# A change to a kernel

A Trainium2 kernel in raw Bass. Each change is traced through the code before it is run; then its result is given, and at the end why.

## The inputs

The reference program's inputs, by name, type and shape:

~~~text
x: float32 [6250, 256]
src: int32 [100000]
dst: int32 [100000]
L0_gnn_W1: float32 [256, 512]
L0_gnn_b1: float32 [512]
L0_gnn_W2: float32 [512, 256]
L0_gnn_b2: float32 [256]
L0_ffn_Wr: float32 [256, 8]
L0_ffn_br: float32 [8]
L0_ffn_W1: float32 [8, 256, 256]
L0_ffn_b1: float32 [8, 256]
L0_ffn_g1: float32 [8, 256]
L0_ffn_be1: float32 [8, 256]
L0_ffn_m1: float32 [8, 256]
L0_ffn_v1: float32 [8, 256]
L0_ffn_W2: float32 [8, 256, 256]
L0_ffn_b2: float32 [8, 256]
L0_ffn_g2: float32 [8, 256]
L0_ffn_be2: float32 [8, 256]
L0_ffn_m2: float32 [8, 256]
L0_ffn_v2: float32 [8, 256]
L0_ffn_Wo: float32 [8, 256, 256]
L0_ffn_bo: float32 [8, 256]
~~~

## The kernel

This version passes the check below. Parts that the changes do not touch are left out, as marked.

~~~python
import itertools
from contextlib import ExitStack
import concourse.bass as bass
from concourse import mybir
F32 = mybir.dt.float32
F16 = mybir.dt.float16
I32 = mybir.dt.int32
ALU = mybir.AluOpType
ACT = mybir.ActivationFunctionType
AX = mybir.AxisListType
ENG = mybir.EngineType
P = 128
N = 6250
D = 256
KD = D // P
HID = 512
KH = HID // P
E_EDGES = 100000
EX = 8
BINS = -(-N // P)
LAST = N - (BINS - 1) * P
NPAD = BINS * P
EP, EF = 125, 800
# ... lines 24 to 59 stand in the diff
                places[PLACES[min(n, 5)][i % 5]].append(done + i)
# ... lines 61 to 73 stand in the diff
def halves_of(x):
    return nhalf(x // EX)
def bins_of(g, half):
    return range(2 * half, min(2 * half + 2, GS[g]))
# ... lines 78 to 90 stand in the diff
MASK = (1 << BITS) - 1
KEYBASE = 0x20000000
# ... lines 93 to 97 left out
def build(nc, x, src, dst, gW1, gb1, gW2, gb2, Wr, br, bn, W1, W2, Wo, bo, out):
    xn_dram = nc.dram_tensor("xn_hilo", (NPAD, 2 * D), F16, kind="Internal").ap()
    x_dram = nc.dram_tensor("x_whole_bins", (NPAD, D), F32, kind="Internal").ap()
    with ExitStack() as ctx:
# ... lines 102 to 108 left out
        accf = acc[:].rearrange("p b d -> p (b d)")
        wsp = [sb(f"wsplit{l}", [P, EX, KD, 2, D], F16) for l in range(3)]
        wrs = sb("wrs", [P, KD, 2, EX], F16)
        gbuf = sb("gbuf", [P, SLOTS, 2 * D], F16)
        onehot = sb("onehot", [P, SLOTS, P], F16)
# ... lines 114 to 117 left out
        bofs = sb("bofs", [1, CHUNKS, RW], I32)
# ... lines 119 to 128 left out
        xt = sb("xt", [P, 2, GT, D], F32)
# ... lines 130 to 134 left out
        h2 = sb("h2", [P, 2, 2, KD, GT * P], F16)
# ... lines 136 to 177 left out
        sm = sb("sm", [BINS, 16], F32)
        smi = sb("smi", [BINS, 8], I32)
# ... lines 180 to 182 left out
        bbc = sb("bbc", [BINS, P], F32)
        dbc = sb("dbc", [BINS, P], F32)
# ... lines 185 to 189 left out
        nst = onehot[:].rearrange("p e n -> p (e n)")[:, 0:4 * 2 * D].rearrange("p (s d) -> p s d", s=4)
        dsg = hs[:].rearrange("p a d -> p (a d)")[:, 0:7 * P].rearrange("p (j q) -> p j q", q=P)
        keyf = [zz[:, i].rearrange("p h n -> p (h n)") for i in range(2)]
        keyi = [k.bitcast(I32) for k in keyf]
        edges = h1[:].rearrange("p a b k n -> p (a b k n)").bitcast(I32)[:, 0:2 * EF].rearrange("p (s n) -> p s n", s=2)
# ... lines 195 to 205 stand in the diff
        srcs = yt32[:, 1024:1024 + NENT]
        h132 = h1[:].rearrange("p a b k n -> p (a b k n)").bitcast(F32)
        Pm = [h132[:, i * NENT:i * NENT + 2 * RE] for i in range(2)]
        PmA = junk[:].bitcast(F32)[:, 0:NBLK * SLOTS]
        xt32 = xt[:].rearrange("p a t d -> p (a t d)")
# ... lines 211 to 217 left out
        PA = ps("PA", [P, 2, 512])
        PB = ps("PB", [P, 2, 512])
# ... lines 220 to 226 stand in the diff
            "edges_in", "x_in", "gnnw_in", "small_in", "consts", "keys", "sorted_step", "turned", "diag",
            "srcf_ready", "counted", "xT_done", "xT_sb", "x_summed", "sum_done", "nmean_ready", "x_squared", "var_ready", "xsd_ready",
            "xrs_ready", "x_stored", "proj_done", "acc_set", "xnhi_ready", "xnd_done", "wd_done", "xnlo_ready", "wlo_dve", "nst_stored0", "nst_stored1",
            "nst_stored2", "nst_stored3", "whi_ready", "wlo_ready",
            "prep_pe", "prep_dve", "prep_act", "firsts", "first_ready", "prep_own", "bn_sqrt", "sched_dve", "sched_pe", "b12_ready",
            "oh_ready", "select", "own", "nmr_ready", "max_ready", "bo_split", "ent_done", "acc_done",
# ... lines 233 to 237 left out
        gat = [sem(f"gathered{i}") for i in range(SLOTS)]
        plan = entry_plan()
        users = bank_users(plan)
        place_of = {u: i for i, u in enumerate(users)}
        third = {}
        for st in range(EX * G):
# ... lines 244 to 277 left out
        def place_by_pe(n):
            return sum(by_pe(i) for i in range(n + 1))
        def place_by_dve(n):
            return n + 1 - place_by_pe(n)
        def rest(n):
            i = place_by_pe(n) - 1
# ... lines 284 to 290 stand in the diff
        NW = 3 * EX + 1
        def piece(n):
# ... lines 293 to 298 left out
        def _(sp):
# ... lines 300 to 324 left out
            def load_weights(pieces):
                for n in pieces:
                    w, width, _, _ = piece(n)
# ... lines 328 to 330 left out
                    elif place(n) >= 4 and old is None:
                        sp.wait_ge(s["sched_pe"], 6 + NBLK)
# ... lines 333 to 352 left out
            def load_x(g):
                _, b = nc.values_load_multi_w_load_instructions(
                    ordi[0:1, FIRST[g]:FIRST[g + 1]], engines=[ENG.SP], min_val=0, max_val=BINS - 1,
                    skip_runtime_bounds_check_because=IN_RANGE)
                for i in range(GS[g]):
                    sp.dma_start(xt[:, g % 2, i, :], x_dram[bass.ds(b[i] * P, P), :]).then_inc(s[f"xt_in{g % 2}"], 16)
            def store(g):
                _, b = nc.values_load_multi_w_load_instructions(
                    ordi[0:1, FIRST[g]:FIRST[g + 1]], engines=[ENG.SP], min_val=0, max_val=BINS - 1,
                    skip_runtime_bounds_check_because=IN_RANGE)
                sp.wait_ge(s["y3_added"], all_thirds(EX * g + EX - 1))
                for i in range(GS[g]):
                    sp.dma_start(out[bass.ds(b[i] * P, P), :], xt[:, g % 2, i, :]).then_inc(s[f"out{g % 2}"], 16)
# ... lines 366 to 376 left out
        def _(pool):
            c = [0]
            def step(ins):
                c[0] += 1
                ins.then_inc(s["consts"], 1)
            pool.memset(acc[:, BINS - 1, :], 0.0).then_inc(s["mem0"], 1)
            step(pool.memset(ident[:], 0.0))
            step(pool.iota(pidx[:], pattern=[[0, 1]], base=0, channel_multiplier=1))
            step(pool.iota(iri[:], pattern=[[1, P]], base=0, channel_multiplier=0))
            step(pool.iota(pcoli[:], pattern=[[1, NBLK]], base=0, channel_multiplier=NBLK))
            step(pool.memset(ones[:], 1.0))
            step(pool.memset(epsln[:], EPS_LN))
# ... lines 389 to 405 stand in the diff
            step(pool.memset(negd[:], -1.0 / D))
            step(pool.tensor_scalar(cmat[:], ident[:], -1.0 / D, None, ALU.add))
            split = [0]
            def bias(ins):
                split[0] += 1
                ins.then_inc(s["bo_split"], 1)
# ... lines 412 to 424 left out
            for k in range(NENT):
                if k == TK_SLOT or k == SLOTS:
                    pool.wait_ge(s["ord_ready"], 1)
                if k >= SLOTS and k % 2 == 0:
                    pool.wait_ge(s["ent_done"], k // 2 - RING + 1)
                pool.indirect_dma_start(gbuf[:, k % SLOTS, :], None, xn_dram,
                                        bass.IndirectOffsetOnAxis(dsti[:, k:k + 1], 0)).then_inc(gat[k % SLOTS], 16)
        @block.scalar
        def _(act):
# ... lines 434 to 448 left out
            def prep(ins):
                ins.then_inc(s["prep_act"], 1)
# ... lines 451 to 472 left out
            def weight_high(n):
                _, width, hi, _ = piece(n)
                act.wait_ge(wst_in[place(n)], 16 * uses(n))
                nc.scalar.activation(hi, stage(n)[:, :, 0:width], ACT.Copy, scale=WS).then_inc(s["whi_ready"], 1)
            def weight_low(n):
                _, width, _, lo = piece(n)
# ... lines 479 to 491 left out
            nc.scalar.activation(nmean[:, 0:2 * XHALF], PL[:, 0, 0:2 * XHALF], ACT.Copy).then_inc(s["nmean_ready"], 1)
# ... lines 493 to 502 left out
            nc.scalar.activation(b12[:], PL[:, 0, :], ACT.Copy).then_inc(s["b12_ready"], 1)
# ... lines 504 to 548 left out
            def deviation(g):
                act.wait_ge(s["var_ready"], g + 1)
                nc.scalar.activation(sd[:, 0:GS[g]], mv[:, 0:GS[g], 1], ACT.Sqrt, bias=epsln[:]).then_inc(s["sd_ready"], 1)
# ... lines 552 to 584 left out
            def weights_T(g):
                act.wait_ge(s["wT_done"], g + 1)
                nc.scalar.activation(wT[:, 0:GS[g] * P], PQ[0:3 * EX, 0:GS[g] * P], ACT.Copy).then_inc(s["wT_sb"], 1)
# ... lines 588 to 635 left out
        def _(dve):
# ... lines 637 to 639 left out
            def partition_signs():
                dve.wait_ge(s["consts"], 2)
                V.tensor_scalar(gray[:, 0:1], pidx[:], 1, None, ALU.logical_shift_right).then_inc(s["diag"], 1)
# ... lines 643 to 650 left out
                V.tensor_scalar(sgn[:], gray[:, 2:10], -2.0, 1.0, ALU.mult, ALU.add).then_inc(s["diag"], 1)
                dve.wait_ge(s["diag"], 11)
                dve.wait_ge(s["consts"], 11)
                for j in range(7):
                    V.tensor_scalar(dsg[:, j, :], ident[:], sgn[:, 1 + j:2 + j], None, ALU.mult).then_inc(s["diag"], 1)
# ... lines 656 to 664 left out
            def batch_norm():
                np_ = [0]
                def own(ins, wait=True):
                    np_[0] += 1
                    ins.then_inc(s["prep_own"], 1)
# ... lines 670 to 679 left out
                for l in range(2):
                    V.tensor_tensor(prw[:, l, 3, :], prw[:, l, 3, :], prm[:, 5 * l + 2, :], ALU.add).then_inc(s["prep_dve"], 1)
# ... lines 682 to 700 left out
            def schedule():
                nS = [0]
                def st(ins, wait=True):
                    nS[0] += 1
                    ins.then_inc(s["sched_dve"], 1)
                    if wait:
# ... lines 707 to 716 stand in the diff
                st(V.tensor_tensor(sm[:, 3:4], sm[:, 2:3], sm[:, 1:2], ALU.subtract))
                st(V.scalar_tensor_tensor(out=sm[:, 5:6], in0=sm[:, 3:4], scalar=64.0, in1=bcol[0:BINS, :],
                                          op0=ALU.mult, op1=ALU.add))
                st(V.tensor_scalar(mb[:], ones[0:BINS, 0:BINS], sm[:, 5:6], None, ALU.mult))
                assert nS[0] == SCHED_B
                yield
                dve.wait_ge(s["sched_pe"], 2)
                st(V.tensor_scalar(Lm[:], PL[0:BINS, 0, 0:BINS], sm[:, 5:6], None, ALU.is_gt))
                yield
                dve.wait_ge(s["sched_pe"], 3)
                st(V.tensor_copy(sm[:, 6:8], PL[0:BINS, 1, 0:2]))
                st(V.tensor_tensor(sm[:, 8:9], sm[:, 6:7], sm[:, 3:4], ALU.add), False)
                st(V.tensor_tensor(sm[:, 9:10], sm[:, 1:2], sm[:, 6:7], ALU.subtract), False)
# ... lines 730 to 748 stand in the diff
                st(V.tensor_copy(ordi[0:1, 0:BINS], PL[0:1, 0, 0:BINS]))
                V.tensor_tensor(PmA.rearrange("p (b n) -> p b n", n=SLOTS),
                                tk[:, 0:SLOTS].unsqueeze(1).broadcast_to([P, NBLK, SLOTS]),
                                pcol[:].unsqueeze(2).broadcast_to([P, NBLK, SLOTS]),
# ... lines 753 to 764 left out
            for level in range(1, 11):
                m = 1 << level
                width = -(-EF // m) * m
                if level == 10:
                    V.tensor_scalar(keyf[1 - cur[0]], keyf[cur[0]], sgn[:, 0:1], None, ALU.mult).then_inc(s["sorted_step"], 1)
# ... lines 770 to 781 left out
            for j in range(1, 8):
# ... lines 783 to 808 left out
                V.tensor_copy(khalf[:], PB[:, 0, :]).then_inc(s["sorted_step"], 1)
                cnt_[0] += 1
                dve.wait_ge(s["sorted_step"], cnt_[0])
# ... lines 812 to 818 stand in the diff
                        halves(keyf[cur[0]], keyf[1 - cur[0]], SW, 1 << d, False)
                    cur[0] = 1 - cur[0]
# ... lines 821 to 828 left out
            turn_at.append(cnt_[0])
            assert cur[0] == SORTED_IN
# ... lines 831 to 838 stand in the diff
            dve.wait_ge(s["sched_pe"], 6)
            V.tensor_copy(pat[:, 0:SLOTS], PL[:, 1, 0:SLOTS]).then_inc(s["firsts"], 1)
            dve.wait_ge(s["firsts"], 2)
            V.tensor_scalar(dsti[:, 0:SLOTS], pati[:, 0:SLOTS], MASK, None, ALU.bitwise_and).then_inc(s["firsts"], 1)
            dve.wait_ge(s["firsts"], 3)
            V.tensor_scalar(dsti[:, 0:SLOTS], dsti[:, 0:SLOTS], N - 1, None, ALU.min).then_inc(s["first_ready"], 1)
            first_columns = slice(0, SLOTS)
            V.tensor_scalar(srcs[:, first_columns].bitcast(I32), pati[:, first_columns], BITS, MASK,
                            ALU.logical_shift_right, ALU.bitwise_and).then_inc(s["firsts"], 1)
            dve.wait_ge(s["firsts"], 4)
            V.tensor_copy(srcs[:, first_columns], srcs[:, first_columns].bitcast(I32)).then_inc(s["firsts"], 1)
            dve.wait_ge(s["firsts"], 5)
            V.scalar_tensor_tensor(out=srel[:, first_columns], in0=bk[:, first_columns], scalar=-float(P),
                                   in1=srcs[:, first_columns], op0=ALU.mult, op1=ALU.add).then_inc(s["firsts"], 1)
            for blk in range(2, NBLK):
                dve.wait_ge(s["sched_pe"], 6 + blk - 1)
                V.tensor_scalar(Pm[blk % 2], tk[:, SLOTS:], pcol[:, blk:blk + 1], None,
                                ALU.is_equal).then_inc(s["select"], 1)
                if blk == 3:
# ... lines 858 to 865 stand in the diff
            dve.wait_ge(s["select"], NBLK + 2)
            V.tensor_scalar(dsti[:, SLOTS:], pati[:, SLOTS:], MASK, None, ALU.bitwise_and).then_inc(s["select"], 1)
            dve.wait_ge(s["select"], NBLK + 3)
            V.tensor_scalar(dsti[:, SLOTS:], dsti[:, SLOTS:], N - 1, None, ALU.min).then_inc(s["ord_ready"], 1)
            def other_rows():
                V.tensor_scalar(srcs[:, SLOTS:].bitcast(I32), pati[:, SLOTS:], BITS, MASK, ALU.logical_shift_right,
                                ALU.bitwise_and).then_inc(s["select"], 1)
                dve.wait_ge(s["select"], NBLK + 4)
                V.tensor_copy(srcs[:, SLOTS:], srcs[:, SLOTS:].bitcast(I32)).then_inc(s["select"], 1)
                dve.wait_ge(s["select"], NBLK + 5)
                V.scalar_tensor_tensor(out=srel[:, SLOTS:], in0=bk[:, SLOTS:], scalar=-float(P), in1=srcs[:, SLOTS:],
                                       op0=ALU.mult, op1=ALU.add).then_inc(s["select"], 1)
                dve.wait_ge(s["select"], NBLK + 6)
            regs = [None]
            def load_bins(c):
                _, regs[0] = nc.values_load_multi_w_load_instructions(
# ... lines 882 to 899 stand in the diff
                ins.then_inc(s["own"], 1)
                count[0] = count[0] + 1
                if wait:
                    dve.wait_ge(s["own"], count[0])
            def x_and_bias(g, half):
                n, par = len(bins_of(g, half)), g % 2
                if half == 0:
                    dve.wait_ge(s[f"xt_in{par}"], loads_upto(g))
                to = xt[:, par, 2 * half:2 * half + n, :]
                V.tensor_tensor(to, to, b12[:].unsqueeze(1).broadcast_to([P, n, D]), ALU.add).then_inc(s["xb_ready"], 1)
            def rows_add(g, half):
                first, n = FIRST[g] + 2 * half, len(bins_of(g, half))
# ... lines 912 to 918 stand in the diff
                    ins = V.tensor_tensor(to, to, accf[:, bass.ds(b[i] * D, D)], ALU.add)
                ins.then_inc(s["x2_ready"], 1)
            def statistics(g, half):
                dve.wait_ge(s["x2_ready"], halves_upto(g, half))
                for i in bins_of(g, half):
                    own(V.bn_stats(stat[:, i, :], xt[:, g % 2, i, :]), i == GS[g] - 1)
# ... lines 925 to 927 left out
                for i in range(GS[g]):
                    ins = V.bn_aggr(mv[:, i, :], stat[:, i, :])
                ins.then_inc(s["var_ready"], 1)
            def shift(g):
                T = GS[g]
                dve.wait_ge(s["sd_ready"], g + 1)
                own(V.reciprocal(rstd[:, 0:T], sd[:, 0:T]))
                V.scalar_tensor_tensor(out=nmr[:, 0:T], in0=mv[:, 0:T, 0], scalar=-1.0, in1=rstd[:, 0:T],
                                       op0=ALU.mult, op1=ALU.mult).then_inc(s["nmr_ready"], 1)
            def y_low(g, half):
                w = len(bins_of(g, half)) * P
                at_ = slice(2 * half * P, 2 * half * P + w)
# ... lines 940 to 942 left out
            def maxima(g):
                T = GS[g]
# ... lines 945 to 949 left out
                V.tensor_scalar(nmx[:, 0:T], mx[:, 0:T], -1.0, None, ALU.mult).then_inc(s["max_ready"], 1)
            def router(g):
                T = GS[g]
                dve.wait_ge(s["ex_ready"], FIRST[g + 1])
# ... lines 954 to 956 left out
            def router_parts(g):
                T = GS[g]
# ... lines 959 to 966 left out
            def biases(g, half):
                n, par = len(bins_of(g, half)), g % 2
                dve.wait_ge(s["bo_done"], halves_upto(g, half))
                dve.wait_ge(s["y3_added"], third[EX * g, half])
                to = xt[:, par, 2 * half:2 * half + n, :].rearrange("p t d -> p (t d)")
                V.tensor_tensor(to, to, PQ[:, 0:n * D], ALU.add).then_inc(s["bo_added"], 1)
# ... lines 973 to 982 left out
            def weigh(x, half):
                g, e = divmod(x, EX)
                T, par = GS[g], g % 2
                if half >= halves_of(x):
                    return
                dve.wait_ge(s["l3_done"], third[x, half])
# ... lines 989 to 991 left out
                    dve.wait_ge(s["own"], own_at[g])
# ... lines 993 to 999 stand in the diff
            def weight_low(n):
                _, width, hi, lo = piece(n)
                dve.wait_ge(s["whi_ready"], n + 1)
                V.scalar_tensor_tensor(out=lo, in0=stage(n)[:, :, 0:width], scalar=WS, in1=hi, op0=ALU.mult,
                                       op1=ALU.subtract).then_inc(s["wlo_dve"], 1)
# ... lines 1005 to 1012 stand in the diff
                        onehots(RING + q)
                if p < len(by_dve):
                    weight_low(by_dve[p])
                if p == PRO_AT["bias"]:
                    for half in range(nhalf(0)):
                        x_and_bias(0, half)
                if p == PRO_AT["rows"]:
                    for half in range(nhalf(0)):
                        rows_add(0, half)
                        statistics(0, half)
                if p == PRO_AT["shift"]:
                    shift(0)
# ... lines 1025 to 1031 stand in the diff
            for x in range(EX * G):
                g, e = divmod(x, EX)
# ... lines 1034 to 1040 stand in the diff
                    y_low(g + 1, 0)
                if after and e == 7:
                    maxima(g + 1)
# ... lines 1044 to 1050 stand in the diff
                    shift(g + 1)
                if after and e == BIAS_AT:
                    x_and_bias(g + 1, 0)
# ... lines 1054 to 1060 stand in the diff
                    statistics(g + 1, 0)
# ... lines 1062 to 1068 stand in the diff
                    y_low(g + 1, 1)
                if e == 0:
# ... lines 1071 to 1074 left out
                if two and e == BIAS_AT:
                    x_and_bias(g + 1, 1)
# ... lines 1077 to 1083 stand in the diff
            for half in range(2):
                weigh(EX * G - 1, half)
        @block.tensor
        def _(pe):
            T_ = nc.tensor
            pa, pb = [x_[:].rearrange("p a n -> p (a n)") for x_ in (PA, PB)]
# ... lines 1090 to 1107 left out
            def prep():
# ... lines 1109 to 1123 left out
                T_.matmul(PL[:, 1, 0:EX], ones[0:1, :], br1[:], start=True, stop=True).then_inc(s["prep_pe"], 1)
# ... lines 1125 to 1169 left out
            def weights_rest(pieces):
                for n in pieces:
                    _, width, hi, _ = piece(n)
# ... lines 1173 to 1176 left out
                    T_.matmul(rest(n)[:, :, 0:width], nid[:], hi, start=False, stop=True).then_inc(s["wd_done"], 1)
# ... lines 1178 to 1189 left out
            for j in range(1, 8):
# ... lines 1191 to 1202 left out
                if j == 5:
                    pe.wait_ge(s["sched_dve"], SCHED_B)
                    T_.matmul(PL[0:BINS, 0, 0:BINS], mb[:], ident[0:BINS, 0:BINS], start=True,
                              stop=True).then_inc(s["sched_pe"], 1)
                rows_rest(XN_AT.get((j, "A"), ()))
# ... lines 1208 to 1224 stand in the diff
                    pe.wait_ge(s["sorted_step"], at(next(turn)))
                    for b in range(4 * hf, 4 * hf + 4):
                        last = T_.transpose(pb[:, b * P:(b + 1) * P], keyf[cur][:, b * P:(b + 1) * P], ident[:])
# ... lines 1228 to 1237 left out
                if j == 4:
# ... lines 1239 to 1241 left out
                    T_.matmul(PL[0:BINS, 0, 1:2], cnt[:, 1:BINS + 1], ones[:, 0:1], start=True,
                              stop=True).then_inc(s["sched_pe"], 1)
                if j == 5:
                    pe.wait_ge(s["sched_dve"], SCHED_B + 1)
                    T_.matmul(PL[0:BINS, 1, 0:2], Lm[:], sm[:, 3:5], start=True, stop=True).then_inc(s["sched_pe"], 1)
                rows_rest(XN_AT.get((j, "B"), ()))
            in_pairs = [n for n in range(NW) if by_pe(n)]
# ... lines 1249 to 1255 stand in the diff
                                 PmA[:, blk * SLOTS:(blk + 1) * SLOTS], start=i == 0, stop=i == NBLK - 1)
            last.then_inc(s["sched_pe"], 1)
            for blk in range(NBLK):
                pe.wait_ge(s["select"], blk + 1)
                for i in range(2):
# ... lines 1261 to 1287 stand in the diff
                if g and not half:
                    pe.wait_ge(s["bo_added"], halves_upto(g, -1))
# ... lines 1290 to 1292 left out
                for i in bins_of(g, half):
# ... lines 1294 to 1332 left out
            def L2(x, h):
# ... lines 1334 to 1341 left out
                for k in range(KD):
                    for wp, yp in PASSES:
                        last = T_.matmul(PB[:, h, 0:w], wsp[1][:, e, k, wp, h * P:(h + 1) * P],
                                         h1[:, e % 2, yp, k, 0:w], start=n == 0, stop=n == 5)
                        n += 1
                last.then_inc(s["l2_done"], 1)
            def L3(x, half):
                g, e = divmod(x, EX)
                if half >= halves_of(x):
# ... lines 1351 to 1372 stand in the diff
            L1(0, 0)
            L1(0, 1)
            for x in range(EX * G):
                g, e = divmod(x, EX)
                after = g + 1 < G
# ... lines 1378 to 1412 left out
            for half in range(2):
# ... lines 1414 to 1420 stand in the diff
W_SORT = 4
# ... lines 1422 to 1424 left out
SCHED_B = 11
SCHED_M = SCHED_B + 9
SCHED_T = SCHED_M + 5
# ... lines 1428 to 1432 left out
def shares(table):
    at, first = {}, 0
# ... lines 1435 to 1437 left out
    return at, first
XN_AT, xn_all = shares([(3, "A", 1), (3, "B", 4), (4, "A", 1), (4, "B", 4), (5, "A", 2), (5, "B", 3),
                        (6, "A", 1), (6, "S", 2), (6, "B", 4), (7, "A", 3)])
assert xn_all == TWOS
WARM_GAP = 10
# ... lines 1443 to 1450 stand in the diff
    from concourse import mybir as _mybir
    from concourse.bass_utils import run_bass_kernel_spmd as _run
# ... lines 1453 to 1465 left out
~~~

## The check

Each version is built for the chip and then run in the instruction-level simulator with its race detector on. The run must end, and the outputs must be finite and agree with the reference within bounds. A version can fail by a data race, a semaphore race, a deadlock, NaN or inf, wrong values, a read of memory that it has not written, or a refusal by the build. The simulator fills memory that was never written with NaN and refuses most reads of bytes that still belong to an earlier tile.

## Change 1, to the kernel above

~~~diff
--- before.py
+++ after.py
@@ -24,36 +24,36 @@
 EDGE_ROWS = [(0, 112), (112, 13)]
 SW = 1024
 NBLK = SW // P
-TILES = -(-E_EDGES // P)
-BOUND = TILES + BINS - 1
+UNIT = 2 * P
+UNITS = -(-E_EDGES // UNIT)
+BOUND = UNITS + BINS - 1
 GT = 4
 GS = [1, 2, 3, 3] + [GT] * 7 + [3] * 4
 G = len(GS)
 FIRST = [sum(GS[:g]) for g in range(G + 1)]
-NENT = BOUND
-NPAIR = NENT // 2
-HE = NENT // 2
 EPC = 10
-CHUNKS = NENT // EPC
+CHUNKS = -(-BOUND // EPC)
+NU = EPC * CHUNKS
+NENT = 2 * NU
 RW = 12
-assert FIRST[G] == BINS and NENT % 2 == 0 and NENT == EPC * CHUNKS
+assert FIRST[G] == BINS and NU <= 512
 SLOTS = 18
 RING = SLOTS // 2
 TK_SLOT = (SLOTS * D - NENT) // D
 RE = (NENT - SLOTS) // 2
 def need(bins):
     return BOUND * bins // BINS
-def pairs_upto(bins):
-    return -(-need(bins) // 2)
-def pairs_for(g):
-    return pairs_upto(FIRST[g + 1])
+def units_upto(bins):
+    return NU if bins == BINS else need(bins)
+def units_for(g):
+    return units_upto(FIRST[g + 1])
 def entry_plan():
-    done = PRO_PAIRS
+    done = PRO_UNITS
     plan = []
     for g in range(G):
         for e in range(EX):
-            goal, left = (pairs_for(g + 1), DUE - e) if e < DUE and g + 1 < G else \
-                (pairs_for(g + 2), EX + DUE - e) if e >= DUE and g + 2 < G else (done, 1)
+            goal, left = (units_for(g + 1), DUE - e) if e < DUE and g + 1 < G else \
+                (units_for(g + 2), EX + DUE - e) if e >= DUE and g + 2 < G else (done, 1)
             n = -(-max(goal - done, 0) // left)
             places = [[] for _ in range(5)]
             for i in range(n):
@@ -61,13 +61,13 @@
             done += n
             plan.append([sorted(p) for p in places])
     flat = [p for step in plan for place in step for p in place]
-    order = iter(range(PRO_PAIRS, done))
+    order = iter(range(PRO_UNITS, done))
     plan = [[[next(order) for _ in place] for place in step] for step in plan]
     for g in range(1, G):
         if nhalf(g) == 2:
             x = EX * (g - 1) + DUE - 1
-            assert sum(len(p) for step in plan[:x] for p in step) + PRO_PAIRS >= pairs_upto(FIRST[g] + 2)
-    assert nhalf(0) == 1 and done == NPAIR and len(flat) == NPAIR - PRO_PAIRS
+            assert sum(len(p) for step in plan[:x] for p in step) + PRO_UNITS >= units_upto(FIRST[g] + 2)
+    assert nhalf(0) == 1 and done == NU and len(flat) == NU - PRO_UNITS
     return plan
 def nhalf(g):
     return 2 if GS[g] > 2 else 1
@@ -78,13 +78,13 @@
 def halves_upto(g, half):
     return sum(nhalf(i) for i in range(g)) + half + 1
 def bank_users(plan):
-    users = [("E", p) for p in range(PRO_PAIRS)]
+    users = [("E", p) for p in range(PRO_UNITS)]
     for x, places in enumerate(plan + [[[]] * 5]):
         for at in range(5):
             if at == 2 and x:
-                users.append(("L", x - 1, 0))
+                users += [("L", x - 1, i) for i in bins_of((x - 1) // EX, 0)]
             if at == 4 and x and halves_of(x - 1) == 2:
-                users.append(("L", x - 1, 1))
+                users += [("L", x - 1, i) for i in bins_of((x - 1) // EX, 1)]
             users += [("E", p) for p in places[at]]
     return users
 BITS = 13
@@ -195,11 +195,12 @@
         cbi = nst[:, 0, 0:2 * (BINS + 1)].bitcast(I32)
         cbf = nst[:, 1, 0:2 * (BINS + 1)].bitcast(F32)
         gb32 = gbuf[:].rearrange("p s d -> p (s d)").bitcast(F32)
-        iotk = gb32[:, 0:NENT]
+        iotu = gb32[:, 0:NU]
+        tu = gb32[:, NU:2 * NU]
+        Mm = gb32[:, 2 * NU:3 * NU]
         tk = gb32[:, SLOTS * D - NENT:SLOTS * D]
-        Mm = gb32[:, 2 * NENT:3 * NENT]
         bk = hT[:].rearrange("p k n -> p (k n)")[:, 0:NENT]
-        prw = gb32[0:2 * EX, 4 * NENT:4 * NENT + 8 * P].rearrange("p (l q n) -> p l q n", l=2, q=4)
+        prw = gb32[0:2 * EX, SLOTS * D - 8 * P:SLOTS * D].rearrange("p (l q n) -> p l q n", l=2, q=4)
         yt32 = yT[:].rearrange("p q a k n -> p (q a k n)").bitcast(F32)
         pat = yt32[:, 0:NENT]
         srcf = yt32[:, 0:EF]
@@ -220,7 +221,7 @@
         PT = ps("PT", [P, 2, 512])
         PN = ps("PN", [P, 2, D])
         PL = ps("PL", [P, 2, D])
-        SHARED = (PN, PL, PT[:, 1, :].rearrange("p (a d) -> p a d", a=2))
+        SHARED = [b[:, i, :] for i in range(2) for b in (PN, PL, PT[:, 1, :].rearrange("p (a d) -> p a d", a=2))]
         PQ = PT[:, 0, :]
         PQk = PQ.rearrange("p (k n) -> p k n", k=KD)
         s = {n: sem(n) for n in (
@@ -284,7 +285,7 @@
             return PA[:, i % 2, :].rearrange("p (a d) -> p a d", a=2)
         def twos(n):
             return range(2 * n, min(2 * n + 2, BINS))
-        def bank(user):
+        def slot(user):
             return SHARED[place_of[user] % len(SHARED)]
         turn_at = []
         block = ctx.enter_context(nc.Block())
@@ -389,17 +390,17 @@
             step(pool.memset(epsbn[:], EPS_BN))
             step(pool.memset(cnt[:], 0.0))
             step(pool.iota(cbi, pattern=[[P, BINS + 1]], base=0, channel_multiplier=0))
-            step(pool.iota(iotk.bitcast(I32), pattern=[[1, NENT]], base=0, channel_multiplier=0))
+            step(pool.iota(iotu.bitcast(I32), pattern=[[1, NU]], base=0, channel_multiplier=0))
             pool.wait_ge(s["consts"], 10)
             step(pool.affine_select(out=ident[:], in_=ident[:], compare_op=ALU.not_equal, fill=1.0, base=0,
                                     pattern=[[-1, P]], channel_multiplier=1))
             step(pool.tensor_copy(iota_row[:], iri[:]))
             step(pool.tensor_copy(pcol[:], pcoli[:]))
             step(pool.tensor_copy(bcol[:], pidx[:]))
-            step(pool.tensor_copy(tk, iotk.bitcast(I32)))
+            step(pool.tensor_copy(tu, iotu.bitcast(I32)))
             step(pool.tensor_copy(cbf, cbi))
             pool.wait_ge(s["consts"], 16)
-            step(pool.tensor_copy(iotk, tk))
+            step(pool.tensor_copy(iotu, tu))
             step(pool.tensor_scalar(nid[:], ident[:], -1.0, None, ALU.mult))
             step(pool.tensor_scalar(wid[:], ident[:], WS, None, ALU.mult))
             step(pool.tensor_scalar(cntb[:], cbf, -1.0, 0.5, ALU.mult, ALU.add))
@@ -707,10 +708,10 @@
                         dve.wait_ge(s["sched_dve"], nS[0])
                 dve.wait_ge(s["sched_pe"], 1)
                 st(V.tensor_scalar(smi[:, 0:2], PL[0:BINS, 0, 0:2], -0.5, E_EDGES / 2.0, ALU.mult, ALU.add))
-                st(V.tensor_scalar(smi[:, 2:3], smi[:, 0:1], 7, None, ALU.logical_shift_right), False)
-                st(V.tensor_scalar(sm[:, 0:1], smi[:, 1:2], 127.0, None, ALU.add))
+                st(V.tensor_scalar(smi[:, 2:3], smi[:, 0:1], UNIT_LOG, None, ALU.logical_shift_right), False)
+                st(V.tensor_scalar(sm[:, 0:1], smi[:, 1:2], UNIT - 1.0, None, ALU.add))
                 st(V.tensor_copy(smi[:, 3:4], sm[:, 0:1]))
-                st(V.tensor_scalar(smi[:, 4:5], smi[:, 3:4], 7, None, ALU.logical_shift_right))
+                st(V.tensor_scalar(smi[:, 4:5], smi[:, 3:4], UNIT_LOG, None, ALU.logical_shift_right))
                 st(V.tensor_copy(sm[:, 1:2], smi[:, 2:3]), False)
                 st(V.tensor_copy(sm[:, 2:3], smi[:, 4:5]), False)
                 st(V.memset(sm[:, 4:5], 1.0))
@@ -730,19 +731,20 @@
                 st(V.tensor_scalar(Rm[:], iota_row[0:BINS, 0:BINS], sm[:, 7:8], None, ALU.is_equal), False)
                 st(V.tensor_scalar(bbc[:], ones[0:BINS, :], bcol[0:BINS, :], None, ALU.mult))
                 st(V.tensor_scalar(dbc[:], ones[0:BINS, :], sm[:, 9:10], None, ALU.mult), False)
-                st(V.tensor_scalar(Mm[0:BINS, :], iotk[0:BINS, :], sm[:, 6:7], None, ALU.is_ge))
-                st(V.scalar_tensor_tensor(out=Mm[0:BINS, :], in0=iotk[0:BINS, :], scalar=sm[:, 8:9],
+                st(V.tensor_scalar(Mm[0:BINS, :], iotu[0:BINS, :], sm[:, 6:7], None, ALU.is_ge))
+                st(V.scalar_tensor_tensor(out=Mm[0:BINS, :], in0=iotu[0:BINS, :], scalar=sm[:, 8:9],
                                           in1=Mm[0:BINS, :], op0=ALU.is_lt, op1=ALU.mult))
                 assert nS[0] == SCHED_M
                 yield
                 dve.wait_ge(s["sched_pe"], 4)
+                st(V.tensor_tensor(tu, iotu, PA[:, 0, 0:NU], ALU.add), False)
+                st(V.tensor_copy(bk.rearrange("p (u i) -> p u i", i=2),
+                                 PB[:, 0, 0:NU].unsqueeze(2).broadcast_to([P, NU, 2])))
                 for i in range(2):
-                    st(V.tensor_copy(bk[:, i * HE:(i + 1) * HE], PB[:, i, 0:HE]), False)
-                    st(V.tensor_tensor(tk[:, i * HE:(i + 1) * HE], iotk[:, i * HE:(i + 1) * HE],
-                                       PA[:, i, 0:HE], ALU.add), False)
-                dve.wait_ge(s["sched_dve"], nS[0])
-                st(V.tensor_scalar(bofs[0:1, :, 0:EPC], bk[0:1, :].rearrange("p (c m) -> p c m", m=EPC), float(D),
-                                   None, ALU.mult))
+                    st(V.tensor_scalar(tk.rearrange("p (u i) -> p u i", i=2)[:, :, i], tu, 2.0, float(i), ALU.mult,
+                                       ALU.add), False)
+                st(V.tensor_scalar(bofs[0:1, :, 0:EPC], bk[0:1, :].rearrange("p (c m i) -> p c m i", m=EPC, i=2)[:, :, :, 0],
+                                   float(D), None, ALU.mult))
                 assert nS[0] == SCHED_T
                 yield
                 dve.wait_ge(s["sched_pe"], 5)
@@ -812,7 +814,7 @@
                 dve.wait_ge(s["turned"], 4 * (j - 1) + 4)
                 compare(khalf[:], PB[:, 1, :], o[:, 0:512], o[:, 512:SW])
                 cur[0] = 1 - cur[0]
-                for d in range(9, 0 if j < 7 else TILE_LOG, -1):
+                for d in range(9, 0 if j < 7 else UNIT_LOG, -1):
                     if d == 1:
                         last_step(keyf[cur[0]], keyf[1 - cur[0]], 2)
                     else:
@@ -831,8 +833,8 @@
             for blk in range(2):
                 V.tensor_scalar(Pm[blk % 2], tk[:, SLOTS:], pcol[:, blk:blk + 1], None,
                                 ALU.is_equal).then_inc(s["select"], 1)
-            def onehots(p):
-                for k in (2 * p, 2 * p + 1):
+            def onehots(u):
+                for k in (2 * u, 2 * u + 1):
                     ins = V.tensor_scalar(onehot[:, k % SLOTS, :], iota_row[:], srel[:, k:k + 1], None, ALU.is_equal)
                 ins.then_inc(s["oh_ready"], 1)
             pati = pat.bitcast(I32)
@@ -858,8 +860,8 @@
                     dve.wait_ge(s["firsts"], 6)
                     dve.wait_ge(s["bo_split"], 7)
                 if blk >= 3:
-                    for p in range(2 * blk - 6, min(2 * blk - 4, RING)):
-                        onehots(p)
+                    for u in range(2 * blk - 6, min(2 * blk - 4, RING)):
+                        onehots(u)
             dve.wait_ge(s["sched_pe"], 6 + NBLK)
             for i in range(2):
                 V.tensor_copy(pat[:, SLOTS + i * RE:SLOTS + (i + 1) * RE], PT[:, i, 0:RE]).then_inc(s["select"], 1)
@@ -882,18 +884,16 @@
                     bofs[0:1, c:c + 1, 0:EPC].rearrange("p c m -> p (c m)"), engines=[ENG.DVE],
                     min_val=0, max_val=(BINS - 1) * D,
                     skip_runtime_bounds_check_because=IN_RANGE)
-            def add_pair(p, mask=True):
-                if 2 * p % EPC == 0:
-                    load_bins(2 * p // EPC)
-                dve.wait_ge(s["ent_done"], p + 1)
-                for i in range(2):
-                    k = 2 * p + i
-                    if i and mask and p + RING < NPAIR:
-                        onehots(p + RING)
-                    if k:
-                        dve.wait_ge(s["acc_done"], k)
-                    to = accf[:, bass.ds(regs[0][k % EPC], D)]
-                    V.tensor_tensor(to, to, bank(("E", p))[:, i, :], ALU.add).then_inc(s["acc_done"], 1)
+            def add_unit(u, mask=True):
+                if u % EPC == 0:
+                    load_bins(u // EPC)
+                dve.wait_ge(s["ent_done"], u + 1)
+                if u:
+                    dve.wait_ge(s["acc_done"], u)
+                to = accf[:, bass.ds(regs[0][u % EPC], D)]
+                V.tensor_tensor(to, to, slot(("E", u)), ALU.add).then_inc(s["acc_done"], 1)
+                if mask and u + RING < NU:
+                    onehots(u + RING)
             count = [0]
             own_at = {}
             def own(ins, wait=True):
@@ -912,7 +912,7 @@
                 _, b = nc.values_load_multi_w_load_instructions(
                     ordi[0:1, first:first + n], engines=[ENG.DVE], min_val=0, max_val=BINS - 1,
                     skip_runtime_bounds_check_because=IN_RANGE)
-                dve.wait_ge(s["acc_done"], min(2 * pairs_upto(first + n), NENT))
+                dve.wait_ge(s["acc_done"], units_upto(first + n))
                 dve.wait_ge(s["xb_ready"], halves_upto(g, half))
                 for i in range(n):
                     to = xt[:, g % 2, 2 * half + i, :]
@@ -993,7 +993,7 @@
                 else:
                     dve.wait_ge(s["y3_added"], third[x - 1, half])
                 for i in range(2 * half, min(2 * half + 2, T)):
-                    ins = V.scalar_tensor_tensor(out=xt[:, par, i, :], in0=bank(("L", x, half))[:, i % 2, :],
+                    ins = V.scalar_tensor_tensor(out=xt[:, par, i, :], in0=slot(("L", x, i)),
                                                  scalar=w64[:, par, i, e:e + 1],
                                                  in1=xt[:, par, i, :], op0=ALU.mult, op1=ALU.add)
                 ins.then_inc(s["y3_added"], 1)
@@ -1005,8 +1005,8 @@
             by_dve = [n for n in range(W_FIRST) if not by_pe(n)]
             dve.wait_ge(s["b12_ready"], 1)
             dve.wait_ge(s["xnhi_ready"], TWOS)
-            for p in range(PRO_PAIRS):
-                add_pair(p, p >= 4)
+            for p in range(PRO_UNITS):
+                add_unit(p, p >= 4)
                 if p == 3:
                     other_rows()
                     for q in range(4):
@@ -1025,7 +1025,7 @@
                 if p == PRO_AT["y_low"]:
                     for half in range(nhalf(0)):
                         y_low(0, half)
-            assert len(by_dve) <= PRO_PAIRS
+            assert len(by_dve) <= PRO_UNITS
             maxima(0)
             for h in range(2):
                 lo1(0, h)
@@ -1034,7 +1034,7 @@
                 after = g + 1 < G
                 two = after and nhalf(g + 1) == 2
                 for p in plan[x][0]:
-                    add_pair(p)
+                    add_unit(p)
                 if x + 1 < EX * G:
                     lo1(x + 1, 0)
                 if after and e == 6:
@@ -1044,7 +1044,7 @@
                 if e == 2:
                     biases(g, 0)
                 for p in plan[x][1]:
-                    add_pair(p)
+                    add_unit(p)
                 if x + 1 < EX * G:
                     lo1(x + 1, 1)
                 if after and e == 5:
@@ -1054,7 +1054,7 @@
                 if x:
                     weigh(x - 1, 0)
                 for p in plan[x][2]:
-                    add_pair(p)
+                    add_unit(p)
                 lo2(x, 0)
                 if two and e == DUE - 1:
                     rows_add(g + 1, 0)
@@ -1062,7 +1062,7 @@
                 if e == 2 and halves_of(x) == 2:
                     biases(g, 1)
                 for p in plan[x][3]:
-                    add_pair(p)
+                    add_unit(p)
                 for n in W_LATE.get(x - 1, ()):
                     weight_low(n)
                 if two and e == 6:
@@ -1077,7 +1077,7 @@
                 if x:
                     weigh(x - 1, 1)
                 for p in plan[x][4]:
-                    add_pair(p)
+                    add_unit(p)
                 if after and e == DUE - 1:
                     rows_add(g + 1, nhalf(g + 1) - 1)
                     statistics(g + 1, nhalf(g + 1) - 1)
@@ -1208,17 +1208,15 @@
                 if j == 6:
                     pe.wait_ge(s["sched_dve"], SCHED_M)
                     pe.wait_ge(s["sorted_step"], upto[0] + 6)
-                    for i in range(2):
-                        T_.matmul(PB[:, i, 0:HE], bbc[:], Mm[0:BINS, i * HE:(i + 1) * HE], start=True, stop=True)
-                        last = T_.matmul(PA[:, i, 0:HE], dbc[:], Mm[0:BINS, i * HE:(i + 1) * HE], start=True, stop=True)
-                    last.then_inc(s["sched_pe"], 1)
+                    T_.matmul(PB[:, 0, 0:NU], bbc[:], Mm[0:BINS, :], start=True, stop=True)
+                    T_.matmul(PA[:, 0, 0:NU], dbc[:], Mm[0:BINS, :], start=True, stop=True).then_inc(s["sched_pe"], 1)
                 if j == 7:
                     pe.wait_ge(s["sched_dve"], SCHED_T)
                     T_.matmul(PL[:, 0, 0:BINS], bbc[:], Rm[:], start=True, stop=True).then_inc(s["sched_pe"], 1)
                 rows_rest(XN_AT.get((j, "S"), ()))
                 cur = (cur + j) % 2
                 if j == 6:
-                    pe.wait_ge(s["sched_dve"], SCHED_T - 1)
+                    pe.wait_ge(s["sched_dve"], SCHED_M + 2)
                 if j == 1 or (j, "A") not in XN_AT and j > 2:
                     warm(pb)
                 for hf in range(2):
@@ -1249,7 +1247,7 @@
             weights_rest(in_pairs[:W_SORT])
             pe.wait_ge(s["firsts"], 1)
             n = next(turn)
-            for i, blk in enumerate([*range(0, NBLK, 2), *range(1, NBLK, 2)]):
+            for i, blk in enumerate([0, 1, 4, 5, 2, 3, 6, 7]):
                 if i % (NBLK // 2) == 0:
                     pe.wait_ge(s["sorted_step"], n - 1 if i == 0 else n)
                 last = T_.matmul(PL[:, 1, 0:SLOTS], keyf[SORTED_IN][:, blk * P:(blk + 1) * P],
@@ -1261,27 +1259,25 @@
                     last = T_.matmul(PT[:, i, 0:RE], keyf[SORTED_IN][:, blk * P:(blk + 1) * P],
                                      Pm[blk % 2][:, i * RE:(i + 1) * RE], start=blk == 0, stop=blk == NBLK - 1)
                 last.then_inc(s["sched_pe"], 1)
-            def evicted(user):
-                at_ = place_of[user]
-                if at_ < len(SHARED):
-                    return
-                last = users[at_ - len(SHARED)]
-                if last[0] == "E":
-                    pe.wait_ge(s["acc_done"], 2 * last[1] + 2)
-                else:
-                    pe.wait_ge(s["y3_added"], third[last[1], last[2]])
-            def entries(p):
-                to = bank(("E", p))
-                if p == 2:
+            def evicted(*now):
+                ahead_ = [users[place_of[u] - len(SHARED)] for u in now if place_of[u] >= len(SHARED)]
+                added = [u for _, u, *_ in [a for a in ahead_ if a[0] == "E"]]
+                weighed = [third[a[1], a[2] // 2] for a in ahead_ if a[0] == "L"]
+                if added:
+                    pe.wait_ge(s["acc_done"], max(added) + 1)
+                if weighed:
+                    pe.wait_ge(s["y3_added"], max(weighed))
+            def entries(u):
+                to = slot(("E", u))
+                if u == 2:
                     pe.wait_ge(s["select"], NBLK + 2)
-                pe.wait_ge(s["oh_ready"], p + 1)
-                evicted(("E", p))
-                for i in range(2):
-                    k = 2 * p + i
+                pe.wait_ge(s["oh_ready"], u + 1)
+                evicted(("E", u))
+                for k in (2 * u, 2 * u + 1):
                     m = k % SLOTS
                     pe.wait_ge(gat[m], 16 * (k // SLOTS + 1))
-                    T_.matmul(to[:, i, :], onehot[:, m, :], gbuf[:, m, 0:D], start=True, stop=False)
-                    last = T_.matmul(to[:, i, :], onehot[:, m, :], gbuf[:, m, D:2 * D], start=False, stop=True)
+                    T_.matmul(to, onehot[:, m, :], gbuf[:, m, 0:D], start=k == 2 * u, stop=False)
+                    last = T_.matmul(to, onehot[:, m, :], gbuf[:, m, D:2 * D], start=False, stop=k == 2 * u + 1)
                 last.then_inc(s["ent_done"], 1)
             def y_T(g, half):
                 pe.wait_ge(s["y_ready"], FIRST[g] + bins_of(g, half)[-1] + 1)
@@ -1351,22 +1347,22 @@
                     return
                 pe.wait_ge(s["z2_ready"], 2 * x + 2)
                 pe.wait_ge(s["lo2_ready"], 2 * x + 2)
-                evicted(("L", x, half))
-                to = bank(("L", x, half))
-                for i in range(2 * half, min(2 * half + 2, GS[g])):
+                evicted(*[("L", x, i) for i in bins_of(g, half)])
+                for i in bins_of(g, half):
+                    to = slot(("L", x, i))
                     n = 0
                     for k in range(KD):
                         for wp, yp in PASSES:
-                            last = T_.matmul(to[:, i % 2, :], h2[:, e % 2, yp, k, i * P:(i + 1) * P],
+                            last = T_.matmul(to, h2[:, e % 2, yp, k, i * P:(i + 1) * P],
                                              wsp[2][:, e, k, wp, :], start=n == 0, stop=n == 5)
                             n += 1
                 last.then_inc(s["l3_done"], 1)
-            for p in range(PRO_PAIRS):
+            for p in range(PRO_UNITS):
                 entries(p)
                 weights_rest(in_pairs[p + W_SORT:p + W_SORT + 1])
                 if p == PRO_AT["y_T"]:
                     y_T(0, 0)
-            assert len(in_pairs) <= PRO_PAIRS + W_SORT
+            assert len(in_pairs) <= PRO_UNITS + W_SORT
             pe.wait_ge(s["wlo_ready"], place_by_pe(W_FIRST - 1))
             pe.wait_ge(s["wlo_dve"], place_by_dve(W_FIRST - 1))
             logits(0)
@@ -1414,7 +1410,7 @@
                 L3(EX * G - 1, half)
 IN_RANGE = ("a bin is a sum of at most BINS - 1 ones of the schedule's masks, or the place of the one in a row "
             "of a permutation matrix, whatever the edges are")
-PRO_PAIRS = 13
+PRO_UNITS = 13
 DUE = 5
 BIAS_AT = 3
 XRS_AT = {2: 8, 4: 2}
@@ -1443,8 +1439,8 @@
 WARM_N = 10
 PASSES = [(0, 0), (0, 1), (1, 0)]
 LOCAL_CUR = 56 % 2
-TILE_LOG = 7
-SORTED_IN = (56 + 28 + 70 - TILE_LOG) % 2
+UNIT_LOG = 8
+SORTED_IN = (56 + 28 + 70 - UNIT_LOG) % 2
 def kernel(**inputs):
     import numpy as _np
     import concourse.bacc as _bacc
~~~

### Trace

1. Hunks in order.
- Constants: tiles of 128 edges become units of 256; `NU`, `NENT = 2 * NU`; `TK_SLOT` and `RE` follow.
- `entry_plan`: counts units and ends at `NU`.
- `bank_users`: one `"L"` user per bin instead of per half.
- `gb32` aliases: `iotu`, `tu`, `Mm` resized, `prw` moved.
- `SHARED`: six half-tiles of PN, PL, `PT[:, 1]`; `bank` becomes `slot`.
- Pool constants: `iotu` and `tu`, same number of `consts` steps.
- `schedule`: shifts by `UNIT_LOG`; new writes of `tu`, `bk`, `tk`, `bofs` on `sched_dve`.
- Sort: one step fewer at `j == 7`; `SORTED_IN`.
- `onehots`: renames.
- `add_unit`: one add and one `acc_done` increment per unit; `rows_add` wait; `weigh` reads `slot`.
- Call sites: renames.
- TensorE: one matmul each into `PB[:, 0]` and `PA[:, 0]`, wait `SCHED_M + 2`, new block order.
- `evicted`, `entries`, `L3`: six slots, four matmuls per group.

2. Sizes. `UNITS` = ceil(100000/256) = 391, `BOUND` = 439, `CHUNKS` = 44, `NU` = 440, `NENT` = 880, `RE` = 431, `TK_SLOT` = 3728 // 256 = 14. Matmul widths 440 and 431 fit the 512 fp32 columns of a bank. `Pm[1]` ends at 880 + 862 = 1742, `srcs` at 1904 and `bk` at 880. The shapes of `h1`, `yT` and `hT` are left out.

3. Plan asserts. `need(1)` = 8, below `PRO_UNITS` = 13. Steps 0 to 4 reach `need(3)` = 26. Steps 5 to 12 spread 27 units as 4, 4, 4, 3, 3, 3, 3, 3 up to `need(6)` = 53. For g = 2, x = 12, the count so far is 50 against `need(5)` = 44. The last goal is `units_upto(49)` = 440, so `done == NU` holds.

4. Aliases in `gb32` (4608 words): `iotu` 0:440, `tu` 440:880, `Mm` 880:1320, `prw` 3584:4608, `tk` 3728:4608. Is each written before it is read? The iota writes `iotu`. After `consts` 10 it is copied to `tu`, and after `consts` 16 (that copy is step 15) it is copied back. `tk` is now first written in `schedule`, both parities, 880 words. It overlaps `prw`; the order of `batch_norm` against `schedule` is in lines left out. Gathers 0 to 13 cover words 0:3584, and slot 14 waits at `k == TK_SLOT`, which protects `tk`.

5. `sched_dve` count after `SCHED_M`: `tu`, `bk`, two `tk` writes, `bofs`. That is five, equal to `SCHED_T = SCHED_M + 5`. The `bk` copy waits for `SCHED_M + 2`, so the `tk` writes find `tu` finished and `bofs` finds `bk` finished. The two `tk` writes name disjoint elements. The only PSUM readers are increments 1 and 2, so `pe.wait_ge(s["sched_dve"], SCHED_M + 2)` covers the reuse of PA and PB. Each instruction has one PSUM input, read by VectorE, which is legal.

6. Sort. At `j == 7` the loop runs d = 9 only instead of 9 and 8. `SORTED_IN` = 146 % 2 = 0 against 147 % 2 = 1 before, one flip fewer, so the assert agrees. The order 0, 1, 4, 5 then 2, 3, 6, 7 matches a last compare at distance 256, two blocks of 128. The body of `halves` is left out.

7. Ring counts. Pool at k = 18 waits `ent_done` 1: unit 0 has consumed `gbuf` slots 0 and 1. At k = 878 it waits 431: unit 430 held k = 860, 861, the same slots. `onehots(u + RING)` overwrites the masks of unit u behind `ent_done` u + 1. `acc_done` rises once per unit to 440, the value of the last `rows_add` wait. No wait asks for more than is produced.

8. Banks of the slots. PN and PL are `[P, 2, D]` fp32, 2 × 256 × 4 = 2048 bytes, one bank each, and `PT[:, 1, :]` is 512 fp32, one bank. With `i` as the outer loop of the comprehension, `SHARED` is PN half 0, PL half 0, PT1 half 0, PN half 1, PL half 1, PT1 half 1. Places n and n + 3 are different columns of one bank on all 128 partitions; places n and n + 6 are the same bytes.

9. Accumulation bits. Can `start=k == 2 * u` break a group in the other half? TensorE runs all four matmuls of a unit, or all six of a bin in `L3`, before the next group opens. The Trainium skill, "PSUM — Partial Sum Buffer", states that matmuls start and complete in program order and that a first matmul clears bits and not data. The finished sum in the other half survives.

10. Same-byte reuse. `evicted` looks up `users[place_of[u] - len(SHARED)]`, six places back. Unit 6 waits `acc_done` 1, the add that read PN half 0. For a bin, `third[a[1], a[2] // 2]` is the `y3_added` value of the half that holds it. The byte reuse is ordered.

11. Same-bank access. Is the reader three places back also finished? The Trainium skill, "PSUM — Partial Sum Buffer", states that two engines on one bank and quadrant collide even at disjoint columns, and that guards must go by bank and not by address.
- Unit 3 writes `PN[:, 1, :]`. It waits `oh_ready` 4 and `gat[6]`, `gat[7]`; `evicted` emits nothing because place 3 is below 6. Masks 0 to 8 are made in the `blk >= 3` loop, before any add. VectorE's `add_unit(0)` reads `PN[:, 0, :]` behind `ent_done` 1 only. Neither side waits for the other.
- Units 4 and 5 stand likewise against adds 1 (PL) and 2 (`PT[:, 1]`).
- Unit 9 writes PN half 1 behind `acc_done` 4 and `oh_ready` 10, the latter issued at `p == 3`. Add 6 reads PN half 0 behind `ent_done` 7, unordered with that write.
- In the main loop through unit 439, unit u waits for the place six back and for a mask issued after add u − 9. Neither wait names the place three back.

Before the change a user owned a whole bank and `evicted` waited three places back, on `2 * last[1] + 2`. That wait is gone. The waits inside `weights_rest`, between the prologue entries, are left out; the printed lines give no edge from add u − 3 to entry u. The finding is a TensorE write and a VectorE read of one PSUM bank with nothing between them.

12. Weighing. Steps 2 to 7 show no refusal, no unmet wait and no unwritten read in the printed lines. Steps 9 and 10 keep the values right apart from collisions. Step 11 is a missing order in the semaphore graph itself, present on every schedule. It first arises in the prologue between `entries(3)` and `add_unit(0)` on PN, and recurs along the 440 units. The remaining doubt is how strictly the detector treats disjoint columns of one bank. The forecast is a data race reported as a PSUM bank conflict.

Verdict before the run: it fails with a data race (chance of passing: 17 in 100).

### Result

The version failed with a data race.

~~~text
PsumBankConflict: PSUM bank conflict (core 0): DVE READ(PN) and the earlier PE WRITE(PN) both use PSUM bank 6, partitions 0-31, and nothing orders them: the earlier instruction is PE instruction #507 and engine DVE is only synchronized with PE instructions through #489.
Prior Instruction I-16456 :  PE Matmult out=[dt.float32@PN_set+256:[[512, 128], [1, 256]]] in=[dt.float16@gbuf_set+3840:[[9216, 128], [1, 256]], dt.float16@onehot_set+896:[[2304, 128], [1, 128]]] start_tensor_calc=False stop_tensor_calc=True tile_size=(128, 128) tile_position=(0, 0)  update:S[ent_done]++1
Current Instruction I-7787 : DVE TensorTensor out=[dt.float32@acc_set:R[DVE_tmp_7790][[12544, 128], [1, 256]]] in=[dt.float32@acc_set:R[DVE_tmp_7790][[12544, 128], [1, 256]], dt.float32@PN_set:[[512, 128], [1, 256]]] op=AluOpType.add  update:S[acc_done]++1
~~~

## Trying a fix

Step 11 found it: PE #507 writes PN at column 256, unit 3, while add 0 reads PN from column 0, and DVE knows PE only through #489. One user per whole bank restores a three-place lookback, for units and for L halves.

~~~diff
--- before.py
+++ after.py
@@ -83,7 +83,7 @@
         for at in range(5):
             if at == 2 and x:
-                users += [("L", x - 1, i) for i in bins_of((x - 1) // EX, 0)]
+                users.append(("L", x - 1, 0))
             if at == 4 and x and halves_of(x - 1) == 2:
-                users += [("L", x - 1, i) for i in bins_of((x - 1) // EX, 1)]
+                users.append(("L", x - 1, 1))
             users += [("E", p) for p in places[at]]
     return users
@@ -222,5 +222,5 @@
         PN = ps("PN", [P, 2, D])
         PL = ps("PL", [P, 2, D])
-        SHARED = [b[:, i, :] for i in range(2) for b in (PN, PL, PT[:, 1, :].rearrange("p (a d) -> p a d", a=2))]
+        SHARED = (PN, PL, PT[:, 1, :].rearrange("p (a d) -> p a d", a=2))
         PQ = PT[:, 0, :]
         PQk = PQ.rearrange("p (k n) -> p k n", k=KD)
@@ -286,6 +286,6 @@
         def twos(n):
             return range(2 * n, min(2 * n + 2, BINS))
-        def slot(user):
-            return SHARED[place_of[user] % len(SHARED)]
+        def slot(user, i=0):
+            return SHARED[place_of[user] % len(SHARED)][:, i, :]
         turn_at = []
         block = ctx.enter_context(nc.Block())
@@ -994,5 +994,5 @@
                     dve.wait_ge(s["y3_added"], third[x - 1, half])
                 for i in range(2 * half, min(2 * half + 2, T)):
-                    ins = V.scalar_tensor_tensor(out=xt[:, par, i, :], in0=slot(("L", x, i)),
+                    ins = V.scalar_tensor_tensor(out=xt[:, par, i, :], in0=slot(("L", x, half), i % 2),
                                                  scalar=w64[:, par, i, e:e + 1],
                                                  in1=xt[:, par, i, :], op0=ALU.mult, op1=ALU.add)
@@ -1263,5 +1263,5 @@
                 ahead_ = [users[place_of[u] - len(SHARED)] for u in now if place_of[u] >= len(SHARED)]
                 added = [u for _, u, *_ in [a for a in ahead_ if a[0] == "E"]]
-                weighed = [third[a[1], a[2] // 2] for a in ahead_ if a[0] == "L"]
+                weighed = [third[a[1], a[2]] for a in ahead_ if a[0] == "L"]
                 if added:
                     pe.wait_ge(s["acc_done"], max(added) + 1)
@@ -1348,7 +1348,7 @@
                 pe.wait_ge(s["z2_ready"], 2 * x + 2)
                 pe.wait_ge(s["lo2_ready"], 2 * x + 2)
-                evicted(*[("L", x, i) for i in bins_of(g, half)])
+                evicted(("L", x, half))
                 for i in bins_of(g, half):
-                    to = slot(("L", x, i))
+                    to = slot(("L", x, half), i % 2)
                     n = 0
                     for k in range(KD):
~~~

Unit 3 now waits acc_done 1, and every later user waits for the reader of its whole bank. The L halves again take one place each, so the lookback and the user order match the passing kernel, which makes a deadlock unlikely. The 256-edge units keep their four-matmul sums. The risk left is a second fault in the new sort, schedule or masks, which the conflict hid. Chance of passing: 86 in 100.

The patched version passed the check.

The run confirms that the patched waits order the banks for the detector and that no second fault shows in the check; it was not run on a chip. The patch cures the fault. It gives up the six-place lookback and the per-bin `"L"` users, and each unit leaves half a bank idle. The forecast's "the user order match the passing kernel" is too strong: 415 pairs became 440 units, so the plan's counts differ.

## Why change 1 failed

The Trainium skill, "PSUM — Partial Sum Buffer", gives the rule: two engines on one bank and quadrant collide even at disjoint columns, so the guard goes by bank. The original kernel was protected because each user held a whole bank and `evicted` looked three places back.

A chip would be harmed when the two accesses collide in time: `PSUM_COLLISION`, status 1004 and mostly wrong reads (not run).

The trace in hindsight. Steps 8 and 11 decided it, and both hold.

The result settles the doubt in step 12: the detector reports disjoint columns of one bank. No run reported step 11's other pairs. Units 4 and 5 stand as unit 3 does. For the main loop, step 11 weighs only two waits of an entry, while TensorE also waits in `L3` on `z2_ready` and `lo2_ready`, which may order some pairs; so "recurs along the 440 units" in step 12 is more than the trace shows. The patched version orders every such pair through the wait for the user three places back.

Steps 2, 4 and 6 rested on left-out shapes, ordering and the body of `halves`, and step 11 on `weights_rest` and, for unit 9, on the left-out `PRO_AT`, which places `y_T` and its wait among the entries. The patched version keeps the code of steps 4 to 7, and of step 3 but for the `"L"` users, which step 3 does not count.

To carry over. When a change cuts a ring of PSUM banks into smaller slots, work out which slots share a 2 KiB bank and a 32-partition quadrant. Then check that any two accesses to those slots by different engines, reads and writes alike, are ordered, not only those to the same bytes.
